# A change to a kernel

A Trainium2 kernel in raw Bass for eight cores. Each change is traced through the code before it is run; then its result is given, and at the end why.

## The inputs

From the reference program:

~~~python
kernel_name = 'mk_seq_preln_d1_jaxref_2048_50e964'
def setup_inputs(seed: int = 0):
    np.random.seed(seed)
    _w = jnp.asarray
    def _L0_attn_setup():
        import jax, jax.numpy as jnp
        import numpy as np
        EPS = 1e-06
        def rms_norm(x, weight):
            xf = x.astype(jnp.float32)
            normed = xf * jax.lax.rsqrt(jnp.mean(xf * xf, axis=-1, keepdims=True) + EPS)
            return normed.astype(x.dtype) * weight
        B, S, E = (2, 4096, 2048)
        H, D, M = (16, 128, 1024)
        key = jax.random.key(seed)
        ks = jax.random.split(key, 8)
        std = 0.02
        return {'query_input': jax.random.normal(ks[0], (B, S, E), dtype=jnp.float32), 'W_in': jax.random.normal(ks[1], (H * D, E), dtype=jnp.float32) * std, 'W_q': jax.random.normal(ks[2], (D, D), dtype=jnp.float32) * std, 'W_k': jax.random.normal(ks[3], (D, D), dtype=jnp.float32) * std, 'W_v': jax.random.normal(ks[4], (D, D), dtype=jnp.float32) * std, 'stored_patterns': jax.random.normal(ks[5], (H, M, D), dtype=jnp.float32) * std, 'norm_query_w': jnp.ones((E,), dtype=jnp.float32), 'norm_retrieved_w': jnp.ones((H * D,), dtype=jnp.float32), 'beta': jnp.asarray(1.0, dtype=jnp.float32)}
    _L0_attn_in = _L0_attn_setup()
    def _L0_ffn_setup():
        import jax, jax.numpy as jnp
        import numpy as np
        HIDDEN = 2048
        INTER = 8192
        B, S = (4, 1024)
        def _qmatmul(x, w_int8, scale):
            y = jnp.einsum('bsh,ho->bso', x, w_int8.astype(x.dtype))
            return y * scale
        key = jax.random.key(seed)
        ks = jax.random.split(key, 7)
        x = jax.random.normal(ks[0], (B, S, HIDDEN), dtype=jnp.float32)
        w_gate = jax.random.randint(ks[1], (HIDDEN, INTER), -128, 128, dtype=jnp.int32).astype(jnp.int8)
        w_up = jax.random.randint(ks[2], (HIDDEN, INTER), -128, 128, dtype=jnp.int32).astype(jnp.int8)
        w_down = jax.random.randint(ks[3], (INTER, HIDDEN), -128, 128, dtype=jnp.int32).astype(jnp.int8)
        s_gate = jax.random.uniform(ks[4], (INTER,), dtype=jnp.float32) * 0.02 + 0.001
        s_up = jax.random.uniform(ks[5], (INTER,), dtype=jnp.float32) * 0.02 + 0.001
        s_down = jax.random.uniform(ks[6], (HIDDEN,), dtype=jnp.float32) * 0.02 + 0.001
        return {'x': x, 'w_gate': w_gate, 'w_up': w_up, 'w_down': w_down, 's_gate': s_gate, 's_up': s_up, 's_down': s_down}
    _L0_ffn_in = _L0_ffn_setup()
    _d = {
        "L0_attn_query_input": _L0_attn_in["query_input"],
        "L0_attn_W_in": _L0_attn_in["W_in"],
        "L0_attn_W_q": _L0_attn_in["W_q"],
        "L0_attn_W_k": _L0_attn_in["W_k"],
        "L0_attn_W_v": _L0_attn_in["W_v"],
        "L0_attn_stored_patterns": _L0_attn_in["stored_patterns"],
        "L0_attn_norm_query_w": _L0_attn_in["norm_query_w"],
        "L0_attn_norm_retrieved_w": _L0_attn_in["norm_retrieved_w"],
        "L0_attn_beta": _L0_attn_in["beta"],
        "L0_ffn_w_gate": _L0_ffn_in["w_gate"],
        "L0_ffn_w_up": _L0_ffn_in["w_up"],
        "L0_ffn_w_down": _L0_ffn_in["w_down"],
        "L0_ffn_s_gate": _L0_ffn_in["s_gate"],
        "L0_ffn_s_up": _L0_ffn_in["s_up"],
        "L0_ffn_s_down": _L0_ffn_in["s_down"],
    }
    _x0 = _d["L0_attn_query_input"]
    _d["L0_attn_query_input"] = jax.random.normal(jax.random.fold_in(jax.random.key(seed), 1), (2, 4096, 2048), dtype=_x0.dtype)
    del _x0
    return _d
~~~

## The kernel

This version passes the check below. Parts that the changes do not touch are left out, as marked.

~~~python
import numpy as np
from contextlib import ExitStack
import concourse.bass as bass
import concourse.mybir as mybir
from concourse.bass_utils import run_bass_kernel_spmd
F32 = mybir.dt.float32
BF16 = mybir.dt.bfloat16
I8 = mybir.dt.int8
I32 = mybir.dt.int32
U8 = mybir.dt.uint8
AF = mybir.ActivationFunctionType
ALU = mybir.AluOpType
NCORE = 8
T = 1024
NT = 8
HT = 512
E = 2048
EC = 16
H = 16
# ... lines 20 to 23 left out
IC = 64
NQ = 4
EPS_LN = 1e-5
# ... lines 27 to 31 left out
O_PJ = 82432
O_A = 84480
O_NS = 117248
O_PAT = 125440
O_FUSE = 0
O_SG = 131072
O_NQT = 133632
O_X = 166400
O_T3 = 182784
# ... lines 41 to 47 stand in the diff
        self.sem = sem
        self.n = 0
        self.ops = []
        self.seen = {}
    def wait(self, *toks):
        for tok in toks:
            if tok is None:
                continue
            sem, val = tok
            if self.seen.get(id(sem), 0) >= val:
                continue
            self.seen[id(sem)] = val
            self.ops.append(lambda En, s=sem, v=val: En.wait_ge(s, v))
    def do(self, fn, *toks):
        self.wait(*toks)
        self.ops.append(fn)
    def tick(self, fn, *toks):
        self.wait(*toks)
        self.n += 1
        self.ops.append(lambda En, fn=fn, s=self.sem: fn(En).then_inc(s, 1))
        return (self.sem, self.n)
class Slot:
    def __init__(self, sem):
        self.sem = sem
        self.n = 0
    def dma(self, lane, dst, src, *toks):
        lane.wait(*toks)
        self.n += 16
        lane.ops.append(lambda En, d=dst, s=src, h=self.sem: En.dma_start(out=d, in_=s).then_inc(h, 16))
        return (self.sem, self.n)
def _build_nc():
# ... lines 79 to 81 left out
    x_d = din("x", [NT, 128, E], F32)
    win_d = din("winT", [H, 128, E], F32)
    mats_d = din("mats", [128, 512], F32)
    cols_d = din("cols", [128, 1 + EC + 2 * IC], F32)
    patT_d = din("patT", [H, 128, M], F32)
    wr_d = din("wr", [128, E], F32)
# ... lines 88 to 94 left out
    with ctx:
        def sb(name, cols, dt):
            return ctx.enter_context(nc.sbuf_tensor(name, [128, cols], dt))
# ... lines 98 to 100 left out
        mats = sb("mats_s", 512, BF16)
        wk, wq, wvT, ident = [mats[:, i * 128:(i + 1) * 128] for i in range(4)]
        gm = wk
        flag = sb("flag_s", 1, I32)
        cols = sb("cols_s", 1 + EC + 2 * IC, F32)
# ... lines 106 to 108 left out
        suc = cols[:, 1 + EC + IC:1 + EC + 2 * IC]
        bsig = sb("bsig_s", 1, F32)
        warm = sb("warm_s", 2, F32)
        rs = sb("rs_s", NT * H, F32)
        bns = sb("bns_s", 2 * 24, F32)
        mv1 = sb("mv1_s", NT * 2, F32)
        u1 = sb("u1_s", NT * 2, F32)
        r1 = sb("r1_s", NT * 2, F32)
        c1 = sb("c1_s", NT * 4, F32)
# ... lines 118 to 124 stand in the diff
        n2 = sb("n2_s", NT, F32)
        nwa = sb("nwa_s", 8, F32)
        nwb = sb("nwb_s", 8, F32)
        npa = sb("npa_s", 8, F32)
        npb = sb("npb_s", 8, F32)
# ... lines 130 to 135 left out
        def sem(name):
            return ctx.enter_context(nc.semaphore(name))
        pe = Lane(sem("pe"))
        act = Lane(sem("act"))
        dve = Lane(sem("dve"))
        pool = Lane(sem("pool"))
# ... lines 142 to 147 stand in the diff
        s_wr = Slot(sem("dwr"))
        s_spill = [Slot(sem("dsp%d" % i)) for i in range(NT)]
        s_wd = [Slot(sem("dwd%d" % i)) for i in range(8)]
        s_sd = Slot(sem("dsd"))
        s_xg = [Slot(sem("dxg%d" % i)) for i in range(3)]
        s_xr = [Slot(sem("dxr%d" % i)) for i in range(4)]
        s_out = [Slot(sem("dout%d" % i)) for i in range(4)]
        def bank(b, n=512, at=0):
            return PS[:, b * 512 + at: b * 512 + at + n]
        t_flag = [None]
        def layer(safe):
            bank_free = [[] for _ in range(8)]
            xb = [fv(O_X, 2048), fv(O_X + 8192, 2048), fv(O_A + 16384, 2048), fv(O_A + 24576, 2048)]
            xg = [fv(O_X, 2048), fv(O_X + 8192, 2048), fv(O_PAT, 2048)]
            ns = [bv(O_NS, 2048), bv(O_NS + 4096, 2048)]
            wb = [bv(O_W + i * 4096, 2048) for i in range(4)]
# ... lines 164 to 167 left out
            pj = [bv(O_PJ + i * 1024, 512) for i in range(2)]
            A = bv(O_A, NT * E)
            A3 = A.rearrange("p (j c) -> p j c", c=E)
            nqT = [bv(O_NQT + hf * 16384, 8192).rearrange("p (ec t) -> p ec t", t=HT) for hf in range(2)]
            x1T = nqT
            t3 = fv(O_T3, 512)
# ... lines 174 to 191 stand in the diff
            for hf, h in slots:
                if not w_heads or w_heads[-1] != h:
                    w_heads.append(h)
                w_index.append(len(w_heads) - 1)
            e_heads = []
# ... lines 197 to 199 left out
            t_w = {}
            w_done = {}
            t_pat = {}
            pat_done = {}
            def load_w(n):
                if n < len(w_heads) and n not in t_w:
                    t_w[n] = s_w[n % 4].dma(pool, wb[n % 4], win_d[w_heads[n]], w_done.get(n - 4))
# ... lines 207 to 216 stand in the diff
                        tok[0] = e.tick(f, tok[0])
                    return run
                ops = [op(lambda En: En.tensor_scalar(dst.bitcast(I32), src.bitcast(I32), -0.5, 1597463007.0,
                                                      ALU.mult, ALU.add), dve)]
                if eng is dve:
                    ya, yb = nwa[:, 0:n], nwb[:, 0:n]
                    for _ in range(3):
                        ops += [op(lambda En: En.tensor_tensor(ya, dst, dst, ALU.mult)),
                                op(lambda En: En.scalar_tensor_tensor(yb, ya, -0.5, src, ALU.mult, ALU.mult)),
                                op(lambda En: En.scalar_tensor_tensor(dst, yb, 1.5, dst, ALU.add, ALU.mult))]
                else:
                    ya, yb = npa[:, 0:n], npb[:, 0:n]
                    for _ in range(3):
                        ops += [op(lambda En: En.tensor_tensor(ya, dst, dst, ALU.mult)),
                                op(lambda En: En.tensor_tensor(yb, ya, src, ALU.mult)),
                                op(lambda En: En.tensor_scalar(ya, yb, -0.5, 1.5, ALU.mult, ALU.add)),
                                op(lambda En: En.tensor_tensor(dst, ya, dst, ALU.mult))]
                return ops
            def run_all(fs):
                for f in fs:
                    f()
            def moments(xt, k, mv, i0, i1, *toks):
                st = bns[:, k * 24:(k + 1) * 24]
                dve.wait(*toks)
                for i in range(i0, i1):
                    t = dve.tick(lambda En, i=i: En.bn_stats(st[:, i * 6:(i + 1) * 6],
                                                             xt[:, i * 512:(i + 1) * 512]))
                if i1 == 4:
                    t = dve.tick(lambda En: En.bn_aggr(mv, st), t)
                return t
            t_c1 = [None] * NT
# ... lines 248 to 278 stand in the diff
                for i in range(n):
                    f = lambda En, i=i: En.transpose(pb[:, i * 128:(i + 1) * 128],
                                                     src[:, (k0 + i) * 128:(k0 + i + 1) * 128], ident)
                    if i < n - 1:
                        pe.do(f)
# ... lines 284 to 291 stand in the diff
                if eng is dve:
                    w3 = nqw[:, k0:k0 + n].unsqueeze(2).to_broadcast([128, n, 128])
                    t = dve.tick(lambda En: En.tensor_tensor(nqT[hf][:, k0:k0 + n, o:o + 128], pb, w3, ALU.mult),
                                 t, t_cols)
# ... lines 296 to 362 stand in the diff
            def kv(n, c, eng, b=7):
                h = e_heads[n]
                pat = patb[n % 2]
                pe.wait(t_pat[n], tg[0], *bank_free[b])
# ... lines 367 to 371 left out
                else:
# ... lines 373 to 379 left out
                            t = pe.tick(f)
                    g = h * MC + (c - 2) * 4
                    dst = v3[:, g:g + 4, 0:D]
                    src = bank(b).rearrange("p (g d) -> p g d", d=D)
# ... lines 384 to 392 stand in the diff
                    t = dve.tick(lambda En: En.tensor_copy(dst, src), t)
                bank_free[b] = [t]
                (t_kT if c < 2 else t_v).setdefault(h, []).append(t)
            t_pj = {}
            def proj(s, k0, k1):
                hf, h = slots[s]
                n = w_index[s]
                if k0 == 0:
                    pe.wait(t_w[n], *bank_free[6])
                w = wb[n % 4]
                for ec in range(k0, k1):
                    if ec % 8 == 0:
                        pe.wait(*t_nqT[hf][ec])
                    f = lambda En, ec=ec: En.matmul(bank(6), w[:, ec * 128:(ec + 1) * 128], nqT[hf][:, ec, :],
                                                    start=(ec == 0), stop=(ec == EC - 1))
# ... lines 408 to 419 stand in the diff
                b = 2 * (p % 2)
                pe.wait(t_pj[s], t_kT[h][p // 2], *bank_free[b], *bank_free[b + 1])
                for i in range(2):
                    mc = 2 * p + i
# ... lines 424 to 433 left out
            def scores_max(s, p):
                hf, h = slots[s]
                scratch = eT[(s + 1) % 2][:, 0:1024]
                dst = eT[s % 2].rearrange("p (mc t) -> p mc t", t=HT)
                pe.wait(t_pj[s], *t_kT[h], *bank_free[0], *bank_free[1])
# ... lines 439 to 442 left out
                t = dve.tick(lambda En: En.tensor_reduce(warm[:, 0:1], bank(0, 1024), mybir.AxisListType.X, ALU.max),
                             t, (act.sem, act.n))
                t = dve.tick(lambda En: En.tensor_scalar(warm[:, 1:2], warm[:, 0:1], -1.0, None, ALU.mult), t)
                t = act.tick(lambda En: En.activation(scratch, bank(0, 1024), AF.Exp, bias=warm[:, 1:2]),
                             t, (pe.sem, pe.n))
                bank_free[0] = [t]
                bank_free[1] = [t]
                pb, t = transposed(7, scratch, 0, 8, t)
# ... lines 451 to 453 left out
            t_A = [None, None]
            def values(s, j):
                hf, h = slots[s]
                b = 4 + j // 2
                o = (j % 2) * 132
                if j % 2 == 0:
                    pe.wait(*bank_free[b])
                pe.wait(t_exp[s], *t_v[h], t_ones)
# ... lines 462 to 469 left out
                if j % 2 == 1:
                    u3 = bank(b, 264).rearrange("p (j c) -> p j c", c=132)
                    j0 = hf * 4 + j - 1
# ... lines 473 to 477 left out
                    bank_free[b] = [t]
                    t_A[hf] = t
            t_spill = [None] * NT
            t_x1T = [[], []]
# ... lines 482 to 491 stand in the diff
            def x1T_part(hf, j, k0, b):
                pb, t = transposed(b, ns[j % 2], k0, 8, t_x1n[j])
                if k0 == 8:
                    nsfree[j % 2] = t
# ... lines 496 to 499 left out
            def rows_g(hf, banks, eng):
                j0 = hf * 4
                js = [j0 + i for i in range(4)]
                plan = []
                tok = {}
# ... lines 505 to 526 stand in the diff
                    tok[("s", c % 2)] = dve.tick(lambda En: En.scalar_tensor_tensor(
                        x[:, cs], aw[c % 2], rq[:, j:j + 1], x[:, cs], ALU.mult, ALU.add),
                        t_x[j], t_rq[0], tok[("w", c % 2)])
                    if c % 2 == 1:
                        ended(j, c // 2, tok[("s", 1)])
                def summed(j, c):
# ... lines 533 to 539 stand in the diff
                    tok[(j, c)] = t
                    if c == 3:
                        t_spill[j] = s_spill[j].dma(sp, x1sp_d[j], xg[j % 3], t)
                def stats(j, c):
                    x, st, mv = xg[j % 3], bns[:, (j % 2) * 24:(j % 2) * 24 + 24], mv2[:, 2 * j:2 * j + 2]
                    u = u1[:, 2 * j:2 * j + 1]
                    t = dve.tick(lambda En: En.bn_stats(st[:, c * 6:(c + 1) * 6], x[:, c * 512:(c + 1) * 512]), tok[(j, c)])
                    if c == 3:
                        t = dve.tick(lambda En: En.bn_aggr(mv, st), t)
                        tok[j] = [dve.tick(lambda En: En.tensor_scalar(u, mv[:, 1:2], e2[:, j:j + 1], None, ALU.add), t)]
                def root(j, n):
                    u = u1[:, 2 * j:2 * j + 2 * n].rearrange("p (j c) -> p j c", c=2)[:, :, 0]
                    tok[j][0] = tok[j + n - 1][0]
                    run_all(newton(r2[:, j:j + n], u, n, tok[j], eng))
                    mv = mv2[:, 2 * j:2 * j + 2 * n].rearrange("p (j c) -> p j c", c=2)[:, :, 0]
                    def shift():
                        t = dve.tick(lambda En: En.scalar_tensor_tensor(n2[:, j:j + n], mv, -1.0, r2[:, j:j + n],
                                                                        ALU.mult, ALU.mult), tok[j][0])
                        for i in range(n):
# ... lines 559 to 566 stand in the diff
                    if j + 3 < NT:
                        load_x(j + 3, t_spill[j], t_x1n[j])
                def x1T_of(j, pos):
                    for k, k0 in enumerate((0, 8)):
# ... lines 571 to 589 stand in the diff
                        for c in range(4):
                            at(p0 + (0, 0, 2, 2)[c], lambda j=j, c=c: summed(j, c))
                            at(p0 + (3, 3, 4, 4)[c], lambda j=j, c=c: stats(j, c))
                        at(p0 + 5, lambda j=j: root(j, 1)())
# ... lines 594 to 615 stand in the diff
                    for _, f in rows_g(hf, [7], eng):
# ... lines 617 to 643 stand in the diff
                        nxt = e_heads.index(slots[s + 1][1])
                    for p in range(4):
                        scores(s, p)
# ... lines 647 to 658 stand in the diff
            fuse = bv(O_FUSE, IC * T).rearrange("p (ic t) -> p ic t", t=T)
            items = [(ic, (0,)) for ic in range(N_HALF)] + [(ic, (1,)) for ic in range(N_HALF)]
            items += [(ic, (0, 1)) for ic in range(N_HALF, IC)]
            NI = len(items)
# ... lines 663 to 666 left out
            sg_free = [None] * 4
            def load_gu(i):
                if i >= NI:
                    return
                ic = items[i][0]
# ... lines 672 to 680 left out
            def item(i, late=None):
                ic, hfs = items[i]
# ... lines 683 to 690 left out
                for k, (b0, w) in enumerate(((bg, wg), (bu, wu))):
                    pe.wait(t_wg[i][k])
                    for n, hf in enumerate(hfs):
                        pe.wait(*bank_free[b0 + n], *t_x1T[hf])
# ... lines 695 to 702 left out
                    if k == 0:
                        t_g = t
                        if late is not None:
                            late()
                    else:
                        t_u = t
                up_done[i] = t_u
                load_gu(i + 2)
# ... lines 711 to 720 stand in the diff
                    bank_free[bu + n] = [t]
                t_fuse[ic] = t
            pv_done = [None]
            def tail_values():
                for j in range(4):
                    values(NS - 1, j)
                pv_done[0] = (pe.sem, pe.n)
# ... lines 728 to 746 left out
            for i in range(NI):
                if i == 0 and not safe:
                    item(0, tail_values)
                else:
                    if i == N_HALF:
                        assert not side
                        t_gend = (dve.sem, dve.n)
                        act.wait(t_gend, t_spill[5], t_x1n[5])
# ... lines 755 to 809 left out
            def down(q, g, j, c):
                ic = g * 4 + c
# ... lines 812 to 814 left out
            for q in range(NQ):
                for g in range(14):
                    pe.wait(t_wd[q * 16 + g], *[t_fuse[g * 4 + c] for c in range(4)])
                    for j in jorder:
                        if g == 0:
                            pe.wait(*bank_free[j])
# ... lines 821 to 826 left out
                pe.wait(t_wd[q * 16 + 14], t_wd[q * 16 + 15], *t_fuse[56:])
# ... lines 828 to 834 left out
                    epilogue(q * 8 + k, t)
                wd_done[q * 16 + 14] = t
                wd_done[q * 16 + 15] = t
                load_wd(q * 16 + 22)
# ... lines 839 to 845 stand in the diff
            e.wait(t_flag[0])
        fast = [e.ops for e in lanes]
        for e in lanes:
            e.ops = []
            e.wait(*ends)
# ... lines 851 to 886 left out
    B, S, E_ = x.shape
    xt = x.reshape(B * S, E_)
    winT = np.ascontiguousarray(f32(L0_attn_W_in).reshape(H, 128, EC, 128).transpose(0, 3, 2, 1)).reshape(H, 128, E)
    mats = np.ascontiguousarray(np.concatenate(
        [f32(L0_attn_W_k), f32(L0_attn_W_q), f32(L0_attn_W_v).T, np.eye(128, dtype=np.float32)], axis=1))
    patT = np.ascontiguousarray(f32(L0_attn_stored_patterns).transpose(0, 2, 1))
    cols = np.ascontiguousarray(np.concatenate(
        [np.broadcast_to(f32(L0_attn_beta).reshape(1, 1), (128, 1)), f32(L0_attn_norm_query_w).reshape(EC, 128).T,
         f32(L0_ffn_s_gate).reshape(IC, 128).T, f32(L0_ffn_s_up).reshape(IC, 128).T], axis=1))
    wr = np.ascontiguousarray(np.broadcast_to(f32(L0_attn_norm_retrieved_w), (128, E)))
# ... lines 897 to 907 left out
        in_maps.append(dict(shared, x=xs))
    return in_maps, (B, S, E_)
def kernel(**inputs):
    in_maps, (B, S, E_) = _prepare(**inputs)
# ... lines 912 to 915 left out
~~~

## The check

Each version is built for the chip and then run in the instruction-level simulator with its race detector on. The run must end, and the outputs must be finite and agree with the reference within bounds. A version can fail by a data race, a semaphore race, a deadlock, NaN or inf, wrong values, a read of memory that it has not written, or a refusal by the build. The simulator fills memory that was never written with NaN and refuses most reads of bytes that still belong to an earlier tile. The race detector takes semaphore waits and drains, with what follows from them, as order. Queue order serves between TensorE's matmuls and transposes, except in the row-tile case below; on another engine it does not order a compute instruction's write after an earlier compute instruction's read, whatever the distance. It also counts as data races, when nothing orders them, two engines on one PSUM bank and 32-partition quadrant, reads included; two matmuls from different row tiles of one tiling mode into one bank and quadrant; and two Pool instructions in which different Q7 cores both read or both write the same 16 partitions, the cores being counted from each operand's start partition. A wait on an engine's compute instruction covers its earlier compute instructions. Most reads of SBUF or PSUM bytes last written under another tensor's name are refused, padding included.

## Change 1, to the kernel above

~~~diff
--- before.py
+++ after.py
@@ -41,7 +41,6 @@
 O_WR = 184832
 O_W = 193024
 ARENA = 209408
-A_ONLY = 10
 N_HALF = 14
 class Lane:
     def __init__(self, sem):
@@ -118,7 +117,7 @@
         ic2 = sb("ic2_s", NT, F32)
         e2 = sb("e2_s", NT, F32)
         ssm = sb("ssm_s", NT, F32)
-        ssq = sb("ssq_s", 2 * NT, F32)
+        ssq = sb("ssq_s", 3 * NT, F32)
         rq = sb("rq_s", NT, F32)
         mv2 = sb("mv2_s", NT * 2, F32)
         r2 = sb("r2_s", NT, F32)
@@ -142,6 +141,8 @@
         sp = Lane(sem("sp"))
         s_cols = Slot(sem("dcols"))
         s_mats = Slot(sem("dmats"))
+        s_xh = Slot(sem("dxh"))
+        s_sc = Slot(sem("dsc"))
         s_x = [Slot(sem("dx%d" % i)) for i in range(4)]
         s_w = [Slot(sem("dw%d" % i)) for i in range(4)]
         s_pat = [Slot(sem("dp%d" % i)) for i in range(2)]
@@ -174,18 +175,19 @@
             aw = [fv(O_T3, 256), fv(O_T3 + 1024, 256)]
             wr = fv(O_WR, 2048)
             t_x = [None] * NT
-            t_cols = s_cols.dma(act, cols[:], cols_d)
+            t_cols = s_cols.dma(act, cols[:, 0:1 + EC], cols_d[:, 0:1 + EC])
             t_mats = s_mats.dma(pool, mats[:], mats_d)
-            for j in range(4):
+            t_xh = s_xh.dma(sp, xb[0][:, 0:1024], x_d[0][:, 0:1024])
+            t_x[0] = s_x[0].dma(sp, xb[0][:, 1024:E], x_d[0][:, 1024:E])
+            for j in range(1, 4):
                 t_x[j] = s_x[j].dma(sp, xb[j], x_d[j])
             t_warm = [dve.tick(lambda En: En.memset(warm[:], 1.0))]
+            t_warm[0] = act.tick(lambda En: En.activation(warm[:, 1:2], warm[:, 0:1], AF.Sigmoid), t_warm[0])
             t_bsig = act.tick(lambda En: En.activation(bsig[:], beta, AF.Sigmoid), t_cols)
             t_warm[0] = act.tick(lambda En: En.sqrt(warm[:, 1:2], warm[:, 0:1]), t_warm[0])
             t_ones = dve.tick(lambda En: En.memset(v3[:, :, D:VW], 1.0))
-            slots = [(0, h) for h in range(A_ONLY)]
-            for h in range(A_ONLY, H):
-                slots += [(0, h), (1, h)]
-            slots += [(1, h) for h in list(range(8, A_ONLY)) + list(range(8))]
+            slots = [(0, h) for h in range(H)]
+            slots += [(1, h) for h in [H - 1] + list(range(8, H - 1)) + list(range(8))]
             NS = len(slots)
             w_heads = []
             w_index = []
@@ -207,10 +209,10 @@
             def load_pat(n):
                 if n < H and n not in t_pat:
                     t_pat[n] = s_pat[n % 2].dma(pool, patb[n % 2], patT_d[e_heads[n]], pat_done.get(n - 2))
-            t_wr = s_wr.dma(sp, wr, wr_d)
-            pool.wait(t_x[0])
-            load_pat(0)
-            load_w(0)
+            t_wr = [None, None]
+            def load_wr():
+                t_wr[0] = s_wr.dma(sp, wr, wr_d, t_w[max(t_w)])
+                t_wr[1] = s_sc.dma(sp, cols[:, 1 + EC:], cols_d[:, 1 + EC:])
             def newton(dst, src, n, tok, eng):
                 def op(f, e=eng):
                     def run():
@@ -248,31 +250,39 @@
             t_nqs = [None] * NT
             nsfree = [None, None]
             t_nqT = [{0: [], 8: []}, {0: [], 8: []}]
-            def ln_in(j, i0=0, i1=4):
+            def ln_in(j, i0=0, i1=4, loaded=None):
                 u, mv = u1[:, 2 * j:2 * j + 2], mv1[:, 2 * j:2 * j + 2]
-                t = moments(xb[j % 4], j % 2, mv, i0, i1, t_x[j])
+                t = moments(xb[j % 4], j % 2, mv, i0, i1, loaded or t_x[j])
                 if i1 < 4:
                     return None
                 dve.do(lambda En: En.tensor_scalar(u[:, 0:1], mv[:, 1:2], EPS_LN, None, ALU.add), t)
                 return dve.tick(lambda En: En.tensor_scalar(u[:, 1:2], mv[:, 1:2], 1.0 + EPS_RMS,
                                                             EPS_RMS * EPS_LN, ALU.mult, ALU.add), t)
-            def ln_cols(j, t):
-                mv, r, c = mv1[:, 2 * j:2 * j + 2], r1[:, 2 * j:2 * j + 2], c1[:, 4 * j:4 * j + 4]
-                t_nb = dve.tick(lambda En: En.tensor_scalar(c[:, 0:1], mv[:, 0:1], r[:, 1:2], -1.0,
-                                                            ALU.mult, ALU.mult), t)
-                dve.do(lambda En: En.tensor_scalar(c[:, 1:2], mv[:, 0:1], r[:, 0:1], -1.0, ALU.mult, ALU.mult))
-                t_c1[j] = dve.tick(lambda En: En.tensor_scalar(c[:, 2:3], r[:, 0:1], 1.0, None, ALU.add))
-                return t_nb
-            def ln_more(j, n):
-                t = dve.tick(lambda En: En.reciprocal(ic2[:, j:j + n], c13[:, j:j + n, 2]), *t_c1[j:j + n])
-                t_ic2[j // 4] = dve.tick(lambda En: En.scalar_tensor_tensor(e2[:, j:j + n], ic2[:, j:j + n], EPS_LN,
-                                                                      ic2[:, j:j + n], ALU.mult, ALU.mult), t)
+            def ln_shift(j, t):
+                return dve.tick(lambda En: En.tensor_scalar(c1[:, 4 * j:4 * j + 1], mv1[:, 2 * j:2 * j + 1],
+                                                            r1[:, 2 * j + 1:2 * j + 2], -1.0, ALU.mult, ALU.mult), t)
             t_ic2 = [None, None]
             c13 = c1[:].rearrange("p (j c) -> p j c", c=4)
-            def ln_apply(j, t_nb):
+            mv13 = mv1[:].rearrange("p (j c) -> p j c", c=2)
+            r13 = r1[:].rearrange("p (j c) -> p j c", c=2)
+            def ln_more(j, n):
+                i = slice(j, j + n)
+                dve.do(lambda En: En.scalar_tensor_tensor(c13[:, i, 1], mv13[:, i, 0], -1.0, r13[:, i, 0],
+                                                          ALU.mult, ALU.mult), (dve.sem, dve.n))
+                t = dve.tick(lambda En: En.tensor_scalar(c13[:, i, 2], r13[:, i, 0], 1.0, None, ALU.add))
+                t = dve.tick(lambda En: En.reciprocal(ic2[:, i], c13[:, i, 2]), t)
+                t_ic2[j // 4] = dve.tick(lambda En: En.scalar_tensor_tensor(e2[:, i], ic2[:, i], EPS_LN, ic2[:, i],
+                                                                            ALU.mult, ALU.mult), t)
+            t_half = {}
+            def ln_apply(j, t_nb, parts=1):
                 r, c = r1[:, 2 * j:2 * j + 2], c1[:, 4 * j:4 * j + 4]
-                t_nqs[j] = pool.tick(lambda En: En.tensor_scalar(ns[j % 2], xb[j % 4], r[:, 1:2], c[:, 0:1],
-                                                                 ALU.mult, ALU.add), t_nb, t_x[j], nsfree[j % 2])
+                w = E // parts
+                for i in range(parts):
+                    cs = slice(i * w, (i + 1) * w)
+                    t_nqs[j] = pool.tick(lambda En, cs=cs: En.tensor_scalar(ns[j % 2][:, cs], xb[j % 4][:, cs], r[:, 1:2],
+                                                                            c[:, 0:1], ALU.mult, ALU.add),
+                                         t_nb, t_x[j], nsfree[j % 2])
+                    t_half[(j, i * w)] = t_nqs[j]
             def transposed(b, src, k0, n, *toks):
                 pb = PSb[:, b * 1024: b * 1024 + n * 128]
                 pe.wait(*bank_free[b], *toks)
@@ -284,8 +294,8 @@
                     else:
                         t = pe.tick(f)
                 return pb.rearrange("p (k t) -> p k t", t=128), t
-            def nqT_part(j, k0, n, b, eng=dve):
-                pb, t = transposed(b, ns[j % 2], k0, n, t_nqs[j], t_mats)
+            def nqT_part(j, k0, n, b, eng=dve, between=None):
+                pb, t = transposed(b, ns[j % 2], k0, n, t_half.get((j, k0 * 128), t_nqs[j]), t_mats)
                 if k0 + n == EC:
                     nsfree[j % 2] = t
                 hf, o = j // 4, (j % 4) * 128
@@ -296,67 +306,102 @@
                 else:
                     act.wait(t)
                     for i in range(n):
+                        if between is not None and i == n // 2:
+                            between()
                         t = act.tick(lambda En, i=i: En.activation(nqT[hf][:, k0 + i, o:o + 128], pb[:, i, :], AF.Identity,
                                                                    scale=nqw[:, k0 + i:k0 + i + 1]))
                 bank_free[b] = [t]
                 t_nqT[hf][k0].append(t)
             def first_rows():
                 t_s = [None] * 4
-                for j in range(4):
-                    u, r = u1[:, 2 * j:2 * j + 2], r1[:, 2 * j:2 * j + 2]
-                    t = ln_in(j)
-                    t = dve.tick(lambda En, u=u: En.reciprocal(u, u), t)
-                    t_s[j] = act.tick(lambda En, u=u, r=r: En.sqrt(r, u), t)
-                    if j == 3:
-                        act.do(lambda En: En.activation(warm[:, 1:2], warm[:, 0:1], AF.Exp), t_warm[0])
-                    if j >= 1:
-                        nqT_part(j - 1, 0, 8, 2 * ((j - 1) % 2), act if j == 2 else dve)
-                    t_nb = ln_cols(j, t_s[j])
-                    ln_apply(j, t_nb)
-                    if j >= 1:
-                        nqT_part(j - 1, 8, 8, 2 * ((j - 1) % 2) + 1, act)
-                    if j == 1:
-                        t = pe.tick(lambda En: En.matmul(bank(7, 128), wk, wq, start=True, stop=True), t_mats)
-                        tg[0] = dve.tick(lambda En: En.tensor_scalar(gm, bank(7, 128), bsig[:, 0:1], None, ALU.mult),
-                                         t, t_bsig)
-                        bank_free[7] = [tg[0]]
-                    if j == 2:
-                        load_pat(1)
-                        load_w(1)
-                for c in range(4):
-                    kv(0, c, dve, 4 + c)
+                def inverse(j):
+                    u = u1[:, 2 * j:2 * j + 2]
+                    t_s[j] = dve.tick(lambda En: En.reciprocal(u, u), (dve.sem, dve.n))
+                def root(j):
+                    t_s[j] = act.tick(lambda En: En.sqrt(r1[:, 2 * j:2 * j + 2], u1[:, 2 * j:2 * j + 2]), t_s[j])
+                def apply(j):
+                    ln_apply(j, ln_shift(j, t_s[j]), 2)
+                def turn(n):
+                    pe.wait(t_mats)
+                    for _ in range(n):
+                        pe.do(lambda En: En.matmul(bank(6, 384), ident, mats[:, 128:512], start=True, stop=True))
+                ln_in(0, 0, 2, t_xh)
+                ln_in(0, 2, 4)
+                inverse(0)
+                root(0)
+                apply(0)
+                pool.wait(t_x[2])
+                load_pat(0)
+                load_w(0)
+                nqT_part(0, 0, 8, 0, act)
+                t_g = pe.tick(lambda En: En.matmul(bank(7, 128), wk, wq, start=True, stop=True), t_mats)
+                ln_in(1)
+                inverse(1)
+                root(1)
+                nqT_part(0, 8, 8, 1, act)
+                ln_in(2, 0, 1)
+                apply(1)
+                ln_in(2, 1, 4)
+                inverse(2)
+                nqT_part(1, 0, 8, 2, act, lambda: root(2))
+                nqT_part(1, 8, 8, 3, act)
+                turn(6)
+                ln_in(3, 0, 1)
+                apply(2)
+                load_pat(1)
+                load_w(1)
+                ln_in(3, 1, 4)
+                inverse(3)
+                root(3)
+                apply(3)
+                load_w(2)
+                nqT_part(2, 0, 8, 0, act)
+                tg[0] = dve.tick(lambda En: En.tensor_scalar(gm, bank(7, 128), bsig[:, 0:1], None, ALU.mult),
+                                 t_g, t_bsig)
+                bank_free[7] = [tg[0]]
+                nqT_part(2, 8, 8, 1)
+                turn(2)
+                kv(0, 0, act, 4)
+                kv(0, 1, act, 5)
+                act.do(lambda En: En.activation(warm[:, 1:2], warm[:, 0:1], AF.Exp), t_warm[0])
+                proj_tiles(0, 2)
                 nqT_part(3, 0, 8, 2)
-                nqT_part(3, 8, 8, 3, act)
+                nqT_part(3, 8, 8, 3)
+                proj_tiles(2, 3)
+                proj_tiles(3, 4)
+                kv(0, 2, dve, 7)
+                kv(0, 3, act, 4)
+                load_w(3)
             def second_rows():
-                jobs = {(1, 1): [lambda: ln_more(0, 4)]}
+                jobs = {(1, 0): [lambda: ln_more(0, 4)], (14, 0): [lambda: ln_more(4, 4)], (11, 0): [load_wr]}
                 def at(s, p, f):
                     jobs.setdefault((s, p), []).append(f)
                 tk = {}
-                def nw(jj, part):
-                    if part == 0:
-                        d, u = r1[:, 2 * jj:2 * jj + 4], u1[:, 2 * jj:2 * jj + 4]
-                        tk[jj] = [tk[jj + 1]]
-                        run_all(newton(d, u, 4, tk[jj], pool))
-                    else:
-                        t = tk[jj][0]
-                        for j in (jj, jj + 1):
-                            tk[j] = ln_cols(j, t)
-                        if jj == 6:
-                            ln_more(4, 4)
                 def stats(j, i0, i1):
-                    tk[j] = ln_in(j, i0, i1)
-                for j, s, p in ((4, 2, 0), (5, 2, 2), (6, 4, 0), (7, 5, 0)):
-                    at(s, p, lambda j=j: stats(j, 0, 2))
-                    at(s, p + 1, lambda j=j: stats(j, 2, 4))
-                for jj, s in ((4, 3), (6, 6)):
-                    at(s, 0, lambda jj=jj: nw(jj, 0))
-                    at(s, 2, lambda jj=jj: nw(jj, 1))
-                for j, s, p in ((4, 3, 2), (5, 3, 3), (6, 6, 3), (7, 7, 1)):
-                    at(s, p, lambda j=j: ln_apply(j, tk[j]))
-                for j, k0, s, p in ((4, 0, 4, 2), (4, 8, 4, 3), (5, 0, 5, 2), (5, 8, 6, 2),
-                                    (6, 0, 7, 2), (6, 8, 8, 2), (7, 0, 8, 3), (7, 8, 9, 2)):
-                    at(s, p, lambda j=j, k0=k0: nqT_part(j, k0, 8, 6))
-                return jobs
+                    tk[j] = [ln_in(j, i0, i1)]
+                def root(j):
+                    run_all(newton(r1[:, 2 * j:2 * j + 2], u1[:, 2 * j:2 * j + 2], 2, tk[j], pool))
+                def apply(j):
+                    ln_apply(j, ln_shift(j, tk[j][0]))
+                for j in range(4, NT):
+                    b = 2 + 3 * (j - 4)
+                    at(b - 2, 0, lambda j=j: load_late(j))
+                    at(b, 3, lambda j=j: stats(j, 0, 2))
+                    at(b + 1, 0, lambda j=j: stats(j, 2, 4))
+                    at(b + 1, 1, lambda j=j: root(j))
+                    at(b + 2, 0, lambda j=j: apply(j))
+                    at(b + 2, 2, lambda j=j: nqT_part(j, 0, 8, 6))
+                    at(b + 3, 2, lambda j=j: nqT_part(j, 8, 8, 6))
+                late = [jobs[k] for k in sorted(jobs)]
+                late = [f for fs in late for f in fs]
+                sums = []
+                for j, s, p in ((0, 9, 0), (1, 9, 3), (2, 12, 0), (3, 12, 3)):
+                    sums.append(lambda j=j: squares(j, 0, 0, 8, t_A[0]))
+                    at(s, p, sums[-1])
+                for j, s, p in ((0, 15, 0), (1, 15, 3), (2, 16, 0), (3, 16, 3)):
+                    sums.append(lambda j=j: squares(j, 1, 8, 14, t_A[0]))
+                    at(s, p, sums[-1])
+                return jobs, late, sums
             t_kT = {}
             tg = [None]
             t_v = {}
@@ -384,9 +429,6 @@
                 if c == 3:
                     pat_done[n] = t
                     load_pat(n + 2)
-                    if n == 0:
-                        load_w(2)
-                        load_w(3)
                 if eng is act:
                     t = act.tick(lambda En: En.activation(dst, src, AF.Copy), t)
                 else:
@@ -408,12 +450,25 @@
                     if ec < EC - 1:
                         pe.do(f)
                 if k1 == EC:
-                    t = pe.tick(f)
-                    if s + 1 == NS or w_index[s + 1] != n:
-                        w_done[n] = t
-                        load_w(n + 4)
-                    t_pj[s] = dve.tick(lambda En: En.tensor_copy(pj[s % 2], bank(6)), t)
-                    bank_free[6] = [t_pj[s]]
+                    projected(s, pe.tick(f))
+            def projected(s, t):
+                n = w_index[s]
+                if s + 1 == NS or w_index[s + 1] != n:
+                    w_done[n] = t
+                    load_w(n + 4)
+                t_pj[s] = dve.tick(lambda En: En.tensor_copy(pj[s % 2], bank(6)), t)
+                bank_free[6] = [t_pj[s]]
+            def proj_tiles(j0, j1):
+                pe.wait(t_w[0])
+                for ec in range(EC):
+                    if ec % 8 == 0:
+                        pe.wait(*t_nqT[0][ec][j0:j1])
+                    f = lambda En, ec=ec: En.matmul(bank(6, (j1 - j0) * 128, j0 * 128), wb[0][:, ec * 128:(ec + 1) * 128],
+                                                    nqT[0][:, ec, j0 * 128:j1 * 128], start=(ec == 0), stop=(ec == EC - 1))
+                    if ec < EC - 1 or j1 < 4:
+                        pe.do(f)
+                    else:
+                        projected(0, pe.tick(f))
             t_exp = {}
             def scores(s, p):
                 hf, h = slots[s]
@@ -482,10 +537,10 @@
             t_x1n = [None] * NT
             def load_x(j, *toks):
                 t_x[j] = s_xg[j % 3].dma(sp, xg[j % 3], x_d[j], *toks)
-            def squares(j, c, *toks):
-                n = 1024
-                t = act.tick(lambda En: En.activation(ns[j % 2][:, 0:n], A3[:, j, c * n:(c + 1) * n], AF.Square,
-                                                      accum_out=ssq[:, 2 * j + c:2 * j + c + 1]), nsfree[j % 2], *toks)
+            def squares(j, c, h0, h1, *toks):
+                a, b = h0 * 128, h1 * 128
+                t = act.tick(lambda En: En.activation(ns[j % 2][:, 0:b - a], A3[:, j, a:b], AF.Square,
+                                                      accum_out=ssq[:, 3 * j + c:3 * j + c + 1]), nsfree[j % 2], *toks)
                 nsfree[j % 2] = t
                 t_ssq[(j, c)] = t
             t_ssq = {}
@@ -505,22 +560,28 @@
                 def at(pos, *fs):
                     plan.extend((pos, f) for f in fs)
                 q, m = rq[:, j0:j0 + 4], ssm[:, j0:j0 + 4]
-                s2 = ssq[:, 2 * j0:2 * j0 + 8].rearrange("p (j c) -> p j c", c=2)
+                s2 = ssq[:, 3 * j0:3 * j0 + 12].rearrange("p (j c) -> p j c", c=3)
                 t_rq = [None]
                 def mean():
+                    cs = (0, 1, 2) if hf == 0 else (0, 1)
                     t = dve.tick(lambda En: En.tensor_tensor(m, s2[:, :, 0], s2[:, :, 1], ALU.add),
-                                 *[t_ssq[(j, c)] for j in js for c in (0, 1)])
+                                 *[t_ssq[(j, c)] for j in js for c in cs])
+                    if hf == 0:
+                        t = dve.tick(lambda En: En.tensor_tensor(m, m, s2[:, :, 2], ALU.add), t)
                     t_rq[0] = dve.tick(lambda En: En.tensor_scalar(m, m, 1.0 / E, EPS_RMS, ALU.mult, ALU.add), t)
                 def ratio():
                     t_rq[0] = dve.tick(lambda En: En.tensor_tensor(q, q, ic2[:, j0:j0 + 4], ALU.mult), t_rq[0], t_ic2[hf])
                 for i, j in enumerate(js):
-                    at(i // 2, lambda j=j: squares(j, 1 - hf, t_A[hf]))
-                at(2, mean, *newton(q, m, 4, t_rq, eng))
+                    if hf == 0:
+                        at(0, lambda j=j: squares(j, 2, 14, 16, t_A[0]))
+                    else:
+                        at(i // 2, lambda j=j: squares(j, 0, 0, 8, t_A[1]))
+                at(2 - (hf == 0), mean, *newton(q, m, 4, t_rq, eng))
                 at(4, ratio)
                 def weighted(j, c):
                     cs = slice(c * 256, (c + 1) * 256)
                     tok[("w", c % 2)] = pool.tick(lambda En: En.tensor_tensor(aw[c % 2], A3[:, j, cs], wr[:, cs], ALU.mult),
-                                                  t_A[hf], t_wr, tok.get(("s", c % 2)))
+                                                  t_A[hf], t_wr[0], tok.get(("s", c % 2)))
                 def summed_w(j, c):
                     x = xg[j % 3]
                     cs = slice(c * 256, (c + 1) * 256)
@@ -533,7 +594,7 @@
                     x = xg[j % 3]
                     cs = slice(c * 512, (c + 1) * 512)
                     t = dve.tick(lambda En: En.scalar_tensor_tensor(
-                        t3, A3[:, j, cs], rq[:, j:j + 1], wr[:, cs], ALU.mult, ALU.mult), t_rq[0], t_wr, tok.get("t3"))
+                        t3, A3[:, j, cs], rq[:, j:j + 1], wr[:, cs], ALU.mult, ALU.mult), t_rq[0], t_wr[0], tok.get("t3"))
                     tok["t3"] = dve.tick(lambda En: En.tensor_tensor(x[:, cs], x[:, cs], t3, ALU.add), t_x[j], t)
                     ended(j, c, tok["t3"])
                 def ended(j, c, t):
@@ -559,8 +620,6 @@
                             tok[j + i] = [t]
                     return shift
                 def x1n(j):
-                    if hf == 0:
-                        squares(j + 4, 1, t_A[1])
                     t_x1n[j] = act.tick(lambda En: En.activation(ns[j % 2], xg[j % 3], AF.Identity,
                                                                  bias=n2[:, j:j + 1], scale=r2[:, j:j + 1]),
                                         tok[j][0], nsfree[j % 2])
@@ -571,19 +630,18 @@
                         at(pos[k], lambda k0=k0: x1T_part(hf, j, k0, banks[(k0 // 8) % len(banks)]))
                 shifts = {}
                 if hf == 0:
-                    for j, p0 in zip(js, (5, 11, 19, 25)):
+                    for j, p0, p1 in zip(js, (6, 17, 28, 39), (19, 28, 40, 51)):
                         for c in range(8):
-                            at(p0 - 1 + c // 2, lambda j=j, c=c: weighted(j, c))
-                            at(p0 + c // 2, lambda j=j, c=c: summed_w(j, c))
+                            at(p0 - 1 + c, lambda j=j, c=c: weighted(j, c))
+                            at(p0 + c, lambda j=j, c=c: summed_w(j, c))
                         for c in range(4):
-                            at(p0 + c + 1, lambda j=j, c=c: stats(j, c))
-                    for j, p0 in ((j0, 16), (j0 + 2, 30)):
-                        at(p0, lambda j=j: shifts.update({j: root(j, 2)}))
-                        at(p0 + 3, lambda j=j: shifts[j]())
-                    for j, p0, pos in ((j0, 19, (21, 22)), (j0 + 1, 20, (23, 24)), (j0 + 2, 33, (35, 36)),
-                                       (j0 + 3, 34, (37, 38))):
-                        at(p0, lambda j=j: x1n(j))
-                        x1T_of(j, pos)
+                            at(p0 + 2 * c + 2, lambda j=j, c=c: stats(j, c))
+                        at(p0 + 9, lambda j=j: shifts.update({j: root(j, 1)}))
+                        at(p0 + 11, lambda j=j: shifts[j]())
+                        at(p1, lambda j=j: x1n(j))
+                        x1T_of(j, (p1 + 2, p1 + 4))
+                    for j, p0 in ((4, 35), (5, 36), (6, 47), (7, 48)):
+                        at(p0, lambda j=j: squares(j, 1, 8, 16, t_A[1]))
                 else:
                     for i, j in enumerate(js):
                         p0 = 6 + 6 * i
@@ -594,22 +652,22 @@
                         at(p0 + 8, lambda j=j: x1n(j))
                         x1T_of(j, (p0 + 10, p0 + 12))
                 return sorted(plan, key=lambda e: e[0])
-            def slow_attention(jobs):
+            def slow_attention(late, sums):
                 for s in range(NS):
                     hf, h = slots[s]
                     if s == 2:
-                        for k in sorted(jobs):
-                            run_all(jobs[k])
+                        run_all(late)
+                    if s == H:
+                        run_all(sums)
                     if hf == 0 and s > 0:
                         for c in range(4):
                             kv(e_heads.index(h), c, dve)
-                    proj(s, 0, EC)
+                    if s > 0:
+                        proj(s, 0, EC)
                     for p in range(4):
                         scores_max(s, p)
                     for j in range(4):
                         values(s, j)
-                for j in range(4):
-                    squares(j, 0, t_A[0])
                 for j in range(3):
                     load_x(j, t_nqs[NT - 1], pat_done[H - 1])
                 for hf, eng in ((0, pool), (1, dve)):
@@ -617,27 +675,19 @@
                         f()
             first_rows()
             def load_late(j):
-                t_x[j] = s_x[j % 4].dma(sp, xb[j % 4], x_d[j], t_nqs[j - 4], t_w[j - 2])
-            load_late(4)
-            load_late(5)
-            if not safe:
-                proj(0, 0, EC)
-            jobs = second_rows()
-            for j, p in ((6, 1), (7, 3)):
-                jobs.setdefault((1, p), []).append(lambda j=j: load_late(j))
+                t_x[j] = s_x[j % 4].dma(sp, xb[j % 4], x_d[j], t_nqs[j - 4], t_w[max(t_w)])
+            jobs, late, sums = second_rows()
             if safe:
-                slow_attention(jobs)
+                slow_attention(late, sums)
                 side = []
             else:
                 side = []
                 for s in range(NS):
                     hf, h = slots[s]
-                    if h == A_ONLY and hf == 0:
-                        for j in range(4):
-                            jobs.setdefault((s + j, 3), []).append(lambda j=j, t=t_A[0]: squares(j, 0, t))
-                    if s == NS - A_ONLY:
+                    if s == H:
                         for j in range(3):
                             load_x(j, t_nqs[NT - 1], pat_done[H - 1])
+                    if s == H + 1:
                         side = rows_g(0, [7], pool)
                     nxt = None
                     if s + 1 < NS and slots[s + 1][0] == 0:
@@ -647,12 +697,12 @@
                         if s + 1 < NS and p < 2:
                             proj(s + 1, 8 * p, 8 * p + 8)
                         if nxt is not None:
-                            kv(nxt, p, act if p % 2 else dve)
+                            kv(nxt, p, dve if p == 2 else act)
                         if s > 0:
                             values(s - 1, p)
                         for f in jobs.get((s, p), ()):
                             f()
-                        while side and side[0][0] <= 4 * (s - (NS - A_ONLY)) + p:
+                        while side and side[0][0] <= 4 * (s - H - 1) + p:
                             side.pop(0)[1]()
                 assert not side
                 side = rows_g(1, [6, 7], dve)
@@ -711,10 +761,10 @@
                 z = (i % 2) if i < 2 * N_HALF + 4 else 2 + i % 2
                 sg = sgs[z][:, 0:512 * nh]
                 t_s = act.tick(lambda En: En.activation(sg, bank(bg, 512 * nh), AF.Silu, scale=sgc[:, ic:ic + 1]),
-                               t_g, t_cols, sg_free[z], pv_done[0])
+                               t_g, t_wr[1], sg_free[z], pv_done[0])
                 c0 = hfs[0] * 512
                 t = dve.tick(lambda En: En.scalar_tensor_tensor(fuse[:, ic, c0:c0 + 512 * nh], bank(bu, 512 * nh),
-                                                                suc[:, ic:ic + 1], sg, ALU.mult, ALU.mult), t_u, t_s, t_cols)
+                                                                suc[:, ic:ic + 1], sg, ALU.mult, ALU.mult), t_u, t_s, t_wr[1])
                 sg_free[z] = t
                 for n in range(nh):
                     bank_free[bg + n] = [t_s]
@@ -839,7 +889,7 @@
                 load_wd(q * 16 + 23)
             return [t_out[k] for k in range(len(pairs) - 4, len(pairs))]
         outs_fast = layer(False)
-        slots_all = [s_cols, s_mats, s_wr, s_sd] + s_x + s_w + s_pat + s_spill + s_wd + s_xg + s_xr + s_out
+        slots_all = [s_cols, s_sc, s_mats, s_wr, s_sd, s_xh] + s_x + s_w + s_pat + s_spill + s_wd + s_xg + s_xr + s_out
         ends = [(e.sem, e.n) for e in (pe, act, dve, pool, sp) if e.n] + [(e.sem, e.n) for e in slots_all]
         lanes = (pe, act, dve, pool, sp)
         for e in lanes:
~~~

### Trace

1. The diff in order.
- `A_ONLY` goes. `ssq` grows from 16 to 24 fp32. Slots `s_xh` and `s_sc` are new.
- `cols` and x tile 0 load in two pieces. A Sigmoid warm-up is added. `slots` becomes 16 hf-0 heads, then (1,15), (1,8..14), (1,0..7).
- `t_wr` becomes a list filled by a late `load_wr`. `ln_cols` splits into `ln_shift` and a batched `ln_more`. `ln_apply` can run in halves through `t_half`.
- `first_rows` is rewritten, with `turn` and `proj_tiles` on bank 6 and kv on banks 4, 5, 7, 4. `second_rows` gets new positions and squares jobs.
- `squares` takes head ranges. The `rows_g` positions move. The slow path takes `late, sums`. FFN waits move to `t_wr[1]`. `slots_all` gains both slots.

2. Space. The printed small tensors, padded to 32 B, come to: mats 1024, flag 32, cols 608, bsig 32, warm 32, rs 512, bns 192, mv1/u1/r1 192, c1 128, ic2/e2/ssm 96, ssq 96, rq 32, mv2 64, r2 and n2 64, nwa to npb 128. That is 3232. With `ARENA` 209408 the total is 212640, against about 208 KiB. The growth is 32 B. Lines 98 to 100 and 130 to 135 are left out, so the exact total cannot be formed, but no printed figure exceeds the limit.

3. Split loads. `ln_in(0, 0, 2, t_xh)` reads columns 0..1023 after `s_xh`, and `ln_in(0, 2, 4)` waits `t_x[0]` for the rest. Does Pool read the first half unordered? `ln_apply` waits `t_nb`, a DVE tick behind the `t_xh` wait, so it is ordered. `s_x[0]` reaches 16, then 32 for tile 4, issued only after `t_nqs[0]`. The ACT nqT path has no `t_cols` wait, but the ACT lane already waited for it at `t_bsig`, and `nqw` lies inside the first 17 columns.

4. `ns` halves. `t_half` holds (j,0) and (j,1024). `nqT_part` at k0=8 looks up 1024, and with `parts=1` it falls back to `t_nqs`. `apply(2)` writes `ns[0]` after `nqT_part(0, 8, ...)` has set `nsfree[0]`, and `apply(3)` follows `nqT_part(1, 8, ...)`. Both are guarded.

5. DVE chains. `bns` half 0 is rewritten by `ln_in(2, 0, 1)` after the `bn_aggr` of tile 0. Is that write after read ordered? `inverse(0)` waits `(dve.sem, dve.n)`, which covers the aggregate. `inverse(1)` does the same for tile 3. `ln_more(0,4)` reads `r1` from ACT, and every `ln_shift` waited `t_s[j]` on DVE. `ln_more(4,4)` at (14,0) follows `apply(7)` at (13,0), whose DVE op waited for Pool's root. Closed.

6. `gm = wk`. The DVE write to `gm` waits `t_g`, the matmul reading `wk`. Could `turn` read `wk` during it? Its moving operand is `mats[:, 128:512]` and its stationary is `ident`, so neither includes `wk`. Every `kv` waits `tg[0]`.

7. Bank 6. `turn` writes 384 columns. `proj_tiles(0,2)` opens columns 0..255, closes at ec=15, and only then does (2,3) start at 256 and (3,4) at 384. A later start clears the whole bank's written bits, but the Trainium skill's PSUM page says data stays, and no earlier group has more to add. The copy in `projected` follows the last matmul and reads 512 written columns. The token slices [0:2], [2:3], [3:4] match append order 0, 1, 2, 3 for keys 0 and 8. No other engine reads bank 6 before that.

8. Banks 4, 5 and 7 in `first_rows`. `kv(0,3,act,4)` waits `bank_free[4]` from `kv(0,0)`, bank 7 waits `tg[0]`, and `values` later waits `bank_free[4]`. Covered.

9. Weights. `projected(0)` queues `load_w(4)`, waiting on `w_done[0]`, ahead of `load_w(3)` on Pool. Is it a cycle? The matmuls behind `w_done[0]` need `apply(3)`, which is already earlier on Pool. Every token waited on was created by an op appended earlier, so no cycle forms. Slots 15 and 16 share `w_index` 15, and `w_done[15]` comes with slot 16.

10. Late tiles, j=4..7: b=2, 5, 8, 11. Loads are at slots 0, 3, 6, 9; apply at 4, 7, 10, 13; nqT parts at (4,2),(5,2) up to (13,2),(14,2). Projection of slot 16 starts at (15,0), after all tokens. Bank 6 jobs sit at p=2, between projections ending at p=1 and starting at p=0. `xb[2]` and `xb[3]` alias A rows 4..7; the first hf-1 value copy follows PE work that waited those transposes, and these waited Pool's reads.

11. Squares. At (9,0) `t_A[0]` comes from `values(7,3)`: heads 0..7 complete. At (15,0) it comes from `values(13,3)`: heads 0..13, exactly range 8..14. Heads 14..15 run at side position 0 in slot 17, with `values(15,3)` done. For hf 1, position 35 is slot 25, p=3; heads 8..15 finished with slot 23's values. `nsfree` links each scratch write with Pool's applies: (9,0) before (10,0) on `ns[0]`, (12,3) before (13,0) on `ns[1]`. `mean` waits three tokens for hf 0 and two for hf 1.

12. `rows_g(0)`. Tile 0: `summed_w` at 6..13, stats 8..14, root 15, shift 17, x1n 19, parts 21 and 23. Tile 1: shift and x1n both at 28, with shift inserted first and a stable sort. Tile 3 ends at 55, and the limit is 4*(31-17)+3=59, so the assertion holds. `xg[0]` for tile 3 reloads at 19 and is used at 39. The shared `npa` is safe: each root opens with a DVE op queued after the shift, `ratio` or apply that waited on the previous Newton chain.

13. Safe path. `late` is flattened before the squares jobs are added, so none runs early. `sums` runs at s=16, after all hf-0 values. `load_wr` is inside `late`, so `t_wr[1]` exists for the FFN. `ends` includes both new slots. Whether left-out lines use `t_wr` is not shown.

14. The riskiest new access is the early Square of partial A with `ns` as scratch; `t_A[0]` evaluated at call time and `nsfree` close it. No fault was found, so the forecast is a pass, with residual risk in left-out lines.

Verdict before the run: it passes the check (chance of passing: 85 in 100).

### Result

The version passed the check. It also gave the right result on a Trainium2 chip.

## Why change 1 passed

A near version failed with a data race:

~~~text
RaceCondition: Single-core race (core 0)
WRITE(mats_s) without proper synchronization with prior op READ(mats_s) which is PE instruction #57, but this WRITE is only synchronized with PE instructions through #33.
Prior Instruction I-111 :  PE Matmult out=[dt.float32@PS_set+3072:[[4096, 128], [1, 512]]] in=[dt.bfloat16@mats_s_set:[[512, 128], [1, 512]], dt.bfloat16@mats_s_set+384:[[512, 128], [1, 128]]] start_tensor_calc=True stop_tensor_calc=True tile_size=(128, 128) tile_position=(0, 0) 
[cut]
~~~

From that version to this one (the hunks that bear on the fault; 3 others are left out):

~~~diff
--- before.py
+++ after.py
@@ -325,5 +325,5 @@
                     pe.wait(t_mats)
                     for _ in range(n):
-                        pe.do(lambda En: En.matmul(bank(6), ident, mats[:, 0:512], start=True, stop=True))
+                        pe.do(lambda En: En.matmul(bank(6, 384), ident, mats[:, 128:512], start=True, stop=True))
                 ln_in(0, 0, 2, t_xh)
                 ln_in(0, 2, 4)
~~~

The easiest place to break is `gm = wk`: the DVE op that sets `tg[0]` overwrites `wk`, columns 0 to 127 of `mats`, and waits only `t_g` and `t_bsig`. `turn(6)` and `turn(2)` are queued on TensorE after the `t_g` matmul, and no token of either reaches that write. The line that keeps it right is `En.matmul(bank(6, 384), ident, mats[:, 128:512], ...)`: its moving operand starts past `wk` and its stationary `ident` is columns 384 to 511.

The near version read `mats[:, 0:512]` into the whole of bank 6. Its message names a PE matmul reading `mats_s` from its start, 512 wide, with a second operand at +384 and output at `PS_set+3072` (6 × 512, bank 6). That matmul is PE #57, while the write is synchronised only through PE #33. The write itself is cut from the message; the only printed write of `mats_s` besides its load is the `gm` scale. Counted in the printed `first_rows` from 1, without waits, the `t_g` matmul is only PE #9. #33 is the last transpose of `nqT_part(1, 8, 8, 3, act)`, which DVE covers through the ACT `root(3)` that `apply(3)` waits for, and #57 is the last matmul of `turn(2)`. The near version's other hunks are not printed, so its own count may differ.

The rule is the check's: a write needs a wait covering earlier reads on another engine, and a wait on one TensorE instruction covers only it and earlier ones. The PSUM results of `turn` are discarded, since `proj_tiles` starts bank 6 afresh. Whether the near version gives wrong values on the chip was not run.

The trace in hindsight. The forecast was right. Step 6 decided it: it asked whether `turn` could read `wk` during the DVE write, and closed that with `mats[:, 128:512]` and `ident`, which is exactly where the near version broke. The final step ranked the early Square of A as riskiest; the near run shows that the `gm` overwrite was the tighter place. Step 2's total rested partly on left-out allocations, and the build settles that it fits. Step 13 left open whether unprinted lines still used `t_wr` as a single token; the pass settles that they do not break the run. Step 7's three column groups in bank 6 are supported by the right result in the simulator and on the chip.

To carry over. When filler matmuls are added to keep TensorE busy, compare every column they read with buffers that another engine overwrites in place, and check that the overwrite's wait covers the last such matmul, or that those it does not cover wait for the overwrite, even if the filler's output is discarded.
